# Starting offset on the final-output and token-sum semaphores (`out_made`, `u_made`) and the waits that count them

A Trainium2 kernel in raw Bass, reviewed for correctness before it was run.

## The reference

~~~python
import numpy as np
import jax
import jax.numpy as jnp
def _softmax(x, axis=-1):
    return jax.nn.softmax(x, axis=axis)
def _gelu(x):
    return jax.nn.gelu(x, approximate=True)
def _silu(x):
    return jax.nn.silu(x)
def _sigmoid(x):
    return jax.nn.sigmoid(x)
def _layernorm(x, axis=-1, eps=1e-05):
    m = jnp.mean(x, axis=axis, keepdims=True)
    v = jnp.var(x, axis=axis, keepdims=True)
    return (x - m) / jnp.sqrt(v + eps)
def _scatter_add(tgt, idx, src, axis=0):
    return tgt.at[idx].add(src)
def _segment_sum(src, seg, n):
    return jax.ops.segment_sum(src, seg, n)
kernel_name = 'mk_metaformer_d1_conv_nchw512_r2_c18b30'
def setup_inputs(seed: int=0):
    np.random.seed(seed)
    _w = jnp.asarray
    def _rec_inputs():
        import jax
        import jax.numpy as jnp
        _gk = jax.random.key(seed)
        x = -0.0003929 + 0.9999 * jax.random.normal(jax.random.fold_in(_gk, 1), (8, 256, 32, 32), jnp.float32)
        return x
    x = _rec_inputs()
    def _L0_conv_setup():
        import jax, jax.numpy as jnp
        import numpy as np
        DIM = 8
        EPS_ATT = 1e-15
        BN_EPS = 1e-05
        def conv2d(x, w, groups=1, padding=0):
            return jax.lax.conv_general_dilated(x, w, window_strides=(1, 1), padding=[(padding, padding), (padding, padding)], dimension_numbers=('NCHW', 'OIHW', 'NCHW'), feature_group_count=groups)
        key = jax.random.key(seed)
        ks = jax.random.split(key, 8)
        B, C, H, W = (8, 256, 32, 32)
        TD = 256
        s = lambda k, shape, fan: jax.random.normal(k, shape, jnp.float32) * (1.0 / np.sqrt(fan))
        return {'x': jax.random.normal(ks[0], (B, C, H, W), jnp.float32), 'qkv_w': s(ks[1], (3 * TD, C, 1, 1), C), 'agg_dw_w': s(ks[2], (3 * TD, 1, 5, 5), 25), 'agg_pw_w': s(ks[3], (3 * TD, 3 * TD // (3 * 32), 1, 1), 8), 'proj_w': s(ks[4], (C, 2 * TD, 1, 1), 2 * TD), 'bn_gamma': jnp.ones((C,), jnp.float32), 'bn_beta': jnp.zeros((C,), jnp.float32), 'bn_mean': jax.random.normal(ks[5], (C,), jnp.float32) * 0.1, 'bn_var': jax.random.uniform(ks[6], (C,), jnp.float32, 0.5, 1.5)}
    _L0_conv_all = _L0_conv_setup()
    _L0_conv_in = {k: v for k, v in _L0_conv_all.items() if k in ('qkv_w', 'agg_dw_w', 'agg_pw_w', 'proj_w', 'bn_gamma', 'bn_beta', 'bn_mean', 'bn_var')}
    del _L0_conv_all
    def _L0_ffn_setup():
        import jax, jax.numpy as jnp
        import numpy as np
        N_CONST = 6
        PARTITIONS_OF_6 = [(6,), (5, 1), (4, 2), (4, 1, 1), (3, 3), (3, 2, 1), (3, 1, 1, 1), (2, 2, 2), (2, 2, 1, 1), (2, 1, 1, 1, 1), (1, 1, 1, 1, 1, 1)]
        N_EXPERTS = 6
        TOP_K = 2
        def _partition_weights():
            w = np.zeros((len(PARTITIONS_OF_6), N_EXPERTS), dtype=np.float32)
            for i, partition in enumerate(PARTITIONS_OF_6):
                for j, part in enumerate(partition):
                    if j < N_EXPERTS:
                        w[i, j] = part / N_CONST
            return jnp.asarray(w)
        key = jax.random.key(seed)
        ks = jax.random.split(key, 6)
        B, S, D, F, E, P = (32, 1024, 256, 341, 6, 11)
        scale_in = 1.0 / np.sqrt(D)
        scale_hid = 1.0 / np.sqrt(F)
        return {'x': jax.random.normal(ks[0], (B, S, D), dtype=jnp.float32), 'router_w': jax.random.normal(ks[1], (P, D), dtype=jnp.float32) * scale_in, 'W1': jax.random.normal(ks[2], (E, D, F), dtype=jnp.float32) * scale_in, 'b1': jax.random.normal(ks[3], (E, F), dtype=jnp.float32) * 0.01, 'W2': jax.random.normal(ks[4], (E, F, D), dtype=jnp.float32) * scale_hid, 'b2': jax.random.normal(ks[5], (E, D), dtype=jnp.float32) * 0.01}
    _L0_ffn_all = _L0_ffn_setup()
    _L0_ffn_in = {k: v for k, v in _L0_ffn_all.items() if k in ('router_w', 'W1', 'b1', 'W2', 'b2')}
    del _L0_ffn_all
    return {'x': x, 'L0_conv_qkv_w': _L0_conv_in['qkv_w'], 'L0_conv_agg_dw_w': _L0_conv_in['agg_dw_w'], 'L0_conv_agg_pw_w': _L0_conv_in['agg_pw_w'], 'L0_conv_proj_w': _L0_conv_in['proj_w'], 'L0_conv_bn_gamma': _L0_conv_in['bn_gamma'], 'L0_conv_bn_beta': _L0_conv_in['bn_beta'], 'L0_conv_bn_mean': _L0_conv_in['bn_mean'], 'L0_conv_bn_var': _L0_conv_in['bn_var'], 'L0_ffn_router_w': _L0_ffn_in['router_w'], 'L0_ffn_W1': _L0_ffn_in['W1'], 'L0_ffn_b1': _L0_ffn_in['b1'], 'L0_ffn_W2': _L0_ffn_in['W2'], 'L0_ffn_b2': _L0_ffn_in['b2']}
def reference(x, L0_conv_qkv_w, L0_conv_agg_dw_w, L0_conv_agg_pw_w, L0_conv_proj_w, L0_conv_bn_gamma, L0_conv_bn_beta, L0_conv_bn_mean, L0_conv_bn_var, L0_ffn_router_w, L0_ffn_W1, L0_ffn_b1, L0_ffn_W2, L0_ffn_b2):
    import jax
    import jax.numpy as jnp
    def _L0_conv_ref(x, qkv_w, agg_dw_w, agg_pw_w, proj_w, bn_gamma, bn_beta, bn_mean, bn_var):
        import jax, jax.numpy as jnp
        import numpy as np
        DIM = 8
        EPS_ATT = 1e-15
        BN_EPS = 1e-05
        def conv2d(x, w, groups=1, padding=0):
            return jax.lax.conv_general_dilated(x, w, window_strides=(1, 1), padding=[(padding, padding), (padding, padding)], dimension_numbers=('NCHW', 'OIHW', 'NCHW'), feature_group_count=groups)
        B, _, H, W = x.shape
        qkv = conv2d(x, qkv_w)
        dw_groups = agg_dw_w.shape[0]
        pw_groups = qkv.shape[1] // agg_pw_w.shape[1]
        agg = conv2d(qkv, agg_dw_w, groups=dw_groups, padding=2)
        agg = conv2d(agg, agg_pw_w, groups=pw_groups)
        ms = jnp.concatenate([qkv, agg], axis=1)
        n_h = ms.shape[1] // (3 * DIM)
        t = ms.reshape(B, n_h, 3 * DIM, H * W).transpose(0, 1, 3, 2)
        q = jax.nn.relu(t[..., :DIM])
        k = jax.nn.relu(t[..., DIM:2 * DIM])
        v = t[..., 2 * DIM:]
        v = jnp.concatenate([v, jnp.ones(v.shape[:-1] + (1,), v.dtype)], axis=-1)
        kv = jnp.einsum('bhnd,bhne->bhde', k, v)
        out = jnp.einsum('bhnd,bhde->bhne', q, kv)
        out = out[..., :-1] / (out[..., -1:] + EPS_ATT)
        out = out.transpose(0, 1, 3, 2).reshape(B, n_h * DIM, H, W)
        out = conv2d(out, proj_w)
        inv = jax.lax.rsqrt(bn_var + BN_EPS) * bn_gamma
        out = out * inv[:, None, None] + (bn_beta - bn_mean * inv)[:, None, None]
        return out
    def _L0_ffn_ref(x, router_w, W1, b1, W2, b2):
        import jax, jax.numpy as jnp
        import numpy as np
        N_CONST = 6
        PARTITIONS_OF_6 = [(6,), (5, 1), (4, 2), (4, 1, 1), (3, 3), (3, 2, 1), (3, 1, 1, 1), (2, 2, 2), (2, 2, 1, 1), (2, 1, 1, 1, 1), (1, 1, 1, 1, 1, 1)]
        N_EXPERTS = 6
        TOP_K = 2
        def _partition_weights():
            w = np.zeros((len(PARTITIONS_OF_6), N_EXPERTS), dtype=np.float32)
            for i, partition in enumerate(PARTITIONS_OF_6):
                for j, part in enumerate(partition):
                    if j < N_EXPERTS:
                        w[i, j] = part / N_CONST
            return jnp.asarray(w)
        pw = _partition_weights()
        token_repr = x.mean(axis=1)
        logits = token_repr @ router_w.T
        probs = jax.nn.softmax(logits, axis=-1)
        topk_vals, topk_idx = jax.lax.top_k(probs, TOP_K)
        topk_vals = topk_vals / topk_vals.sum(axis=-1, keepdims=True)
        expert_weights = jnp.einsum('bk,bke->be', topk_vals, pw[topk_idx])
        expert_weights = jnp.where(expert_weights > 1e-06, expert_weights, 0.0)
        h = jax.nn.gelu(jnp.einsum('bsd,edf->ebsf', x, W1) + b1[:, None, None, :], approximate=False)
        out_e = jnp.einsum('ebsf,efd->ebsd', h, W2) + b2[:, None, None, :]
        return jnp.einsum('be,ebsd->bsd', expert_weights, out_e)
    def _gn(v, G=32, eps=1e-05):
        B_, C_, H_, W_ = v.shape
        g = v.reshape(B_, G, C_ // G, H_, W_)
        m = jnp.mean(g, axis=(2, 3, 4), keepdims=True)
        s = jnp.var(g, axis=(2, 3, 4), keepdims=True)
        return ((g - m) / jnp.sqrt(s + eps)).reshape(v.shape)
    def _ln_c(v, eps=1e-06):
        m = jnp.mean(v, axis=1, keepdims=True)
        s = jnp.var(v, axis=1, keepdims=True)
        return (v - m) / jnp.sqrt(s + eps)
    def _ln_t(v, eps=1e-05):
        m = jnp.mean(v, axis=-1, keepdims=True)
        s = jnp.var(v, axis=-1, keepdims=True)
        return (v - m) / jnp.sqrt(s + eps)
    def _to_tokens(v):
        B_, C_, H_, W_ = v.shape
        return v.reshape(B_, C_, H_ * W_).transpose(0, 2, 1)
    def _from_tokens(t, like):
        B_, C_, H_, W_ = like.shape
        return t.transpose(0, 2, 1).reshape(B_, C_, H_, W_)
    x = x + _L0_conv_ref(_ln_c(x), L0_conv_qkv_w, L0_conv_agg_dw_w, L0_conv_agg_pw_w, L0_conv_proj_w, L0_conv_bn_gamma, L0_conv_bn_beta, L0_conv_bn_mean, L0_conv_bn_var)
    t = _to_tokens(x)
    t = t + _L0_ffn_ref(_ln_t(t), L0_ffn_router_w, L0_ffn_W1, L0_ffn_b1, L0_ffn_W2, L0_ffn_b2)
    x = _from_tokens(t, x)
    return x
_drawn_inputs = setup_inputs
def setup_inputs(seed=0):
    import zlib
    import numpy as np
    out = dict(_drawn_inputs(seed))
    spreads = {'L0_conv_bn_gamma': (1.0, 0.6), 'L0_conv_bn_beta': (0.0, 0.1)}
    factors = {'L0_conv_bn_var': 17.264, 'L0_ffn_b1': 8.0, 'L0_ffn_b2': 8.0, 'L0_conv_agg_pw_w': 2.971}
    for name, (base, spread) in spreads.items():
        noise = np.random.default_rng([zlib.crc32(name.encode()), seed]).standard_normal(out[name].shape)
        drawn = base * np.exp(spread * noise) if base else spread * noise
        out[name] = jnp.asarray(drawn.astype(out[name].dtype))
    for name, factor in factors.items():
        out[name] = (out[name] * factor).astype(out[name].dtype)
    return out
~~~

## The kernel before

This version passed the check below.

Parts that the change does not touch are left out, as marked.

~~~python
import numpy as np
from contextlib import ExitStack
import concourse.bass as bass
from concourse import mybir
F32 = mybir.dt.float32
U32 = mybir.dt.uint32
ALU = mybir.AluOpType
ACT = mybir.ActivationFunctionType
AX_X = mybir.AxisListType.X
P = 128
B, C, HH, WW = 8, 256, 32, 32
T = HH * WW
CT = C // P
QKV = 3 * C
QT = QKV // P
DIM = 8
TAPS = 5
E, F = 6, 341
FT = (E * F + P - 1) // P
NP_ = 11
CH = 512
NCH = T // CH
TT = T // P
HG = P // DIM
RD = P + HG
WB = 4
LAG = 2
LN_C_EPS, LN_T_EPS, ATT_EPS, BN_EPS = 1e-6, 1e-5, 1e-15, 1e-5
CENTER = (TAPS // 2) * TAPS + TAPS // 2
TAP_ORDER = [CENTER] + [t for t in range(TAPS * TAPS) if t != CENTER]
PAIR_OPS = 2 * TAPS * TAPS
DW_OPS = QT * TAPS * TAPS
# ... lines 33 to 77 left out
BANKED = ("qkv", "agg", "kv", "stats", "rbc", "att", "back", "tok", "logits", "ffn")
def fills(order):
    return {it: n for n, it in enumerate([it for it in order if it[0] in BANKED])}
def build(nc, x, w_qkv, w_dw, w_pw, w_proj, bn, bn_rows, w_router, w1, b1, w2, b2, parts, out):
    with ExitStack() as ctx:
        def sb(name, shape, dt=F32):
            return ctx.enter_context(nc.sbuf_tensor(name, shape, dt))
        def sem(name):
            return ctx.enter_context(nc.semaphore(name))
# ... lines 87 to 133 left out
        ob = sb("ob", [P, CT])
        acc = ctx.enter_context(nc.psum_tensor("acc", [P, CT, NCH, CH], F32))
        wbk = [ctx.enter_context(nc.psum_tensor(f"wbk{i}", [P, CH], F32)) for i in range(WB)]
        w_loaded = sem("w_loaded")
        x_loaded = sem("x_loaded")
        yr_loaded = sem("yr_loaded")
        w2_loaded = sem("w2_loaded")
        out_stored = sem("out_stored")
        consts_made = sem("consts_made")
        setup_pool = sem("setup_pool")
        col_means = sem("col_means")
        centred = sem("centred")
        bn_root = sem("bn_root")
        setup_dve = sem("setup_dve")
        bank_filled = sem("bank_filled")
        bank_drained = sem("bank_drained")
        squared = [sem(f"squared{i}") for i in range(2)]
        summed = [sem(f"summed{i}") for i in range(2)]
        ln_chain = [sem(f"ln_chain{i}") for i in range(2)]
        diag_made = [sem(f"diag_made{i}") for i in range(2)]
        normed = [sem(f"normed{i}") for i in range(2)]
        taps = sem("taps")
        kvm_made = sem("kvm_made")
        q_relued = sem("q_relued")
        rden_made = sem("rden_made")
        att_scaled = sem("att_scaled")
        projected = sem("projected")
        y_made = sem("y_made")
        u_made = sem("u_made")
        max_made = sem("max_made")
        exp_made = sem("exp_made")
        route = sem("route")
        w2_scaled = sem("w2_scaled")
        ffn_done = sem("ffn_done")
        out_made = sem("out_made")
        ew_chain = sem("ew_chain")
        pool_gate = sem("pool_gate")
        dve_gate = sem("dve_gate")
        ROUTE = 13
        N_W = 11 + HG
        block = ctx.enter_context(nc.Block())
        ORD = {k: schedule(*k) for k in ((1, 0, 0), (1, 0, 1), (1, 1, 1), (0, 1, 1), (0, 1, 0))}
        FIL = {k: fills(o) for k, o in ORD.items()}
        NF = {k: len(f) for k, f in FIL.items()}
        assert all(n % WB == 0 for n in NF.values())
        FULL = (1, 1, 1)
        B1 = NF[1, 0, 0]
        B2 = B1 + NF[1, 0, 1]
        B8 = B2 + (B - 2) * NF[FULL]
        B9 = B8 + NF[0, 1, 1]
        def fill_of_qkv(s_prev_kind, m, c):
            return FIL[s_prev_kind]["qkv", m, c]
        def run_steps(eng, step):
            step((1, 0, 0), 0, 0, 0)
            step((1, 0, 1), 1, 1, B1)
            with eng.Fori(0, (B - 2) // 2) as it:
                step(FULL, it * 2 + 2, 0, it * (2 * NF[FULL]) + B2)
                step(FULL, it * 2 + 3, 1, it * (2 * NF[FULL]) + (B2 + NF[FULL]))
            step((0, 1, 1), B, 0, B8)
            step((0, 1, 0), B + 1, 1, B9)
        @block.sync
        def _(sp):
            for dst, src in ((wq, w_qkv), (wp, w_proj), (w1s, w1)):
                sp.dma_start(dst[:], src.rearrange("(k p) n -> p k n", p=P)).then_inc(w_loaded, 16)
            sp.dma_start(xa[:], x[0].rearrange("(k p) n -> p k n", p=P)).then_inc(x_loaded, 16)
            sp.dma_start(dww[:], w_dw.rearrange("(k p) n -> p k n", p=P)).then_inc(w_loaded, 16)
            sp.dma_start(rws[:], w_router.rearrange("(k p) n -> p k n", p=P)).then_inc(w_loaded, 16)
            sp.dma_start(b2s[:], b2.rearrange("(k p) n -> p k n", p=P)).then_inc(w_loaded, 16)
            sp.dma_start(b1s[:], b1).then_inc(w_loaded, 16)
            sp.dma_start(bnc[:], bn).then_inc(w_loaded, 16)
            sp.dma_start(pws[:], parts.rearrange("p (t n) -> p t n", n=NP_)).then_inc(w_loaded, 16)
            for i in range(2):
                sp.dma_start(tn[:, i, 0:C], bn_rows[i:i + 1, :].to_broadcast([P, C])).then_inc(w_loaded, 16)
            for g in range(HG):
                sp.dma_start(pw[g * DIM:(g + 1) * DIM, :, :], w_pw.rearrange("i (m n) -> i m n", m=QT)
                             ).then_inc(w_loaded, 16)
            sp.dma_start(w2s[:], w2.rearrange("(t p) n -> p t n", p=P)).then_inc(w2_loaded, 16)
            sp.dma_start(yr[:], x[0].rearrange("(k p) n -> p k n", p=P)).then_inc(yr_loaded, 16)
            def load_xa(s):
                sp.wait_ge(normed[0], s * 2)
                sp.dma_start(xa[:], x[bass.ds(s, 1)].rearrange("o (k p) n -> p (o k) n", p=P)
                             ).then_inc(x_loaded, 16)
            def load_w2():
                sp.dma_start(w2s[:], w2.rearrange("(t p) n -> p t n", p=P)).then_inc(w2_loaded, 16)
            def store(j):
                for m in range(CT):
                    sp.wait_ge(out_made, j * CT + (m + 1))
                    sp.dma_start(out[bass.ds(j, 1), m * P:(m + 1) * P].rearrange("o p n -> p (o n)"),
                                 yr[:, m, :]).then_inc(out_stored, 16)
            def load_yr(j):
                sp.wait_ge(out_stored, j * (16 * CT))
                sp.dma_start(yr[:], x[bass.ds(j, 1)].rearrange("o (k p) n -> p (o k) n", p=P)
                             ).then_inc(yr_loaded, 16)
            load_xa(1)
            with sp.Fori(0, B - 2) as j:
                load_xa(j + 2)
                sp.wait_ge(ffn_done, j + 1)
                load_w2()
                store(j)
                load_yr(j + 1)
            sp.wait_ge(ffn_done, B - 1)
            load_w2()
            store(B - 2)
            load_yr(B - 1)
            store(B - 1)
            sp.wait_ge(out_stored, B * CT * 16)
        @block.tensor
        def _(pe):
            pe.wait_ge(w_loaded, 16 * N_W)
            pe.wait_ge(consts_made, 1)
            af = acc[:].rearrange("p a b n -> p (a b) n")
            for n in range(FT * P // CH):
                for k in range(CT):
                    last = nc.tensor.matmul(af[:, n, :], mean_w[:], w1s[:, k, n * CH:(n + 1) * CH],
                                            start=(k == 0), stop=(k == CT - 1))
            for dst, src in ((wbk[0][:, :], lambda k: wq[:, k, 0:CH]),
                             (wbk[1][:, 0:QKV - CH], lambda k: wq[:, k, CH:QKV]),
                             (wbk[2][:, 0:NP_], lambda k: rws[:, k, :])):
                for k in range(CT):
                    last = nc.tensor.matmul(dst, mean_w[:], src(k), start=(k == 0), stop=(k == CT - 1))
            last.then_inc(col_means, 1)
            pe.wait_ge(centred, 1)
            def step(kind, s, par, base):
                j = s - 2
                cur = qkvs[par]
                n = 0
                for it in ORD[kind]:
                    what = it[0]
                    if what == "proj":
                        h = it[1]
                        for c in range(NCH):
                            for m in range(CT):
                                for g in range(2):
                                    if c == 0 and m == 0 and g == 0:
                                        pe.wait_ge(bank_drained, base + (FIL[kind]["back", h, NCH - 1, 1] + 1))
                                        pe.wait_ge(out_made, j * CT)
                                    last = nc.tensor.matmul(acc[:, m, c, :], wp[:, 2 * h + g, m * P:(m + 1) * P],
                                                            ac[:, g, c * CH:(c + 1) * CH],
                                                            start=(h == 1 and g == 0), stop=(h == 0 and g == 1),
                                                            skip_group_check=True)
                        if h == 0:
                            last.then_inc(projected, 1)
                        continue
                    if what not in BANKED:
                        continue
                    if not isinstance(base, int) or base + n - (WB - 1) > 0:
                        pe.wait_ge(bank_drained, base + (n - (WB - 1)))
                    b = wbk[n % WB]
                    n += 1
                    if what == "qkv":
                        m, c = it[1:]
                        if m == 0 and c == 0:
                            pe.wait_ge(normed[0], s * 2 + 2)
                        for k in range(CT):
                            last = nc.tensor.matmul(b[:], wq[:, k, m * P:(m + 1) * P], xn[:, k, c * CH:(c + 1) * CH],
                                                    start=(k == 0), stop=(k == CT - 1))
                    elif what == "agg":
                        m, c = it[1:]
                        jj = s - 2 if m >= 4 else s - 1
                        if c == 0 and m % 2 == 0:
                            pe.wait_ge(taps, jj * DW_OPS + (m // 2 + 1) * PAIR_OPS)
                        if m < 2:
                            last = nc.tensor.matmul(b[:], pw[:, m, :], dwo[:, m, c * CH:(c + 1) * CH],
                                                    start=True, stop=True)
                        else:
                            for i in range(CH // P):
                                o = c * CH + i * P
                                last = nc.tensor.matmul(b[:, i * P:(i + 1) * P], dwo[:, m, o:o + P], pw[:, m, :],
                                                        start=True, stop=True)
                    elif what == "tok":
                        t = it[1]
                        for i in range(4):
                            last = nc.tensor.transpose(b[:, i * P:(i + 1) * P], cur[:, 2 + i, t * P:(t + 1) * P],
                                                       ident[:])
                    elif what == "kv":
                        h, g = it[1:]
                        if g == 0:
                            src = ("agg", 5, NCH - 1) if h else ("tok", TT - 1)
                            pe.wait_ge(bank_drained, base + (FIL[kind][src] + 1))
                        for t in range(TT):
                            last = nc.tensor.matmul(b[:, 0:P + 1], kt[:, t, g, :], vt[:, t, g, 0:P + 1],
                                                    start=(t == 0), stop=(t == TT - 1))
                    elif what == "att":
                        h, t = it[1:]
                        if t == 0:
                            pe.wait_ge(kvm_made, j * 8 + (4 if h else 8))
                            if h == 0:
                                pe.wait_ge(q_relued, j * 2 + 2)
                        for g in range(2):
                            last = nc.tensor.matmul(b[:, g * RD:(g + 1) * RD], qr[:, g, t * P:(t + 1) * P],
                                                    kvm[:, g, :], start=True, stop=True)
                    elif what == "back":
                        h, c, g = it[1:]
                        if g == 0:
                            pe.wait_ge(att_scaled, j * 4 + ((0 if h else 2) + c + 1))
                        for i in range(CH // P):
                            last = nc.tensor.transpose(b[:, i * P:(i + 1) * P], kt[:, c * (CH // P) + i, g, :],
                                                       ident[:])
                    elif what == "stats":
                        L, i = it[1:]
                        jj = s if L == 0 else j
                        src = (0,) if (L == 0 and i == 0) else (1,) if L == 0 else (0, 1)
                        for q in src:
                            pe.wait_ge(summed[L], jj * 2 + (q + 1))
                            data = rb[L][:, :] if q == 0 else (xn if L == 0 else tn)[:, 0, :]
                            for t in range(TT):
                                last = nc.tensor.matmul(b[:, q * TT + t:q * TT + t + 1], data[:, t * P:(t + 1) * P],
                                                        mean_w[:, 0:1], start=True, stop=True)
                    elif what == "rbc":
                        L, c = it[1:]
                        if c == 0:
                            pe.wait_ge(diag_made[L], (s if L == 0 else j) + 1)
                        last = nc.tensor.matmul(b[:], ones[:], rb[L][:, c * CH:(c + 1) * CH], start=True, stop=True)
                    elif what == "logits":
                        pe.wait_ge(u_made, j * 2 + 2)
                        for k in range(CT):
                            last = nc.tensor.matmul(b[:, 0:NP_], us[:, k:k + 1].to_broadcast([P, P]), rws[:, k, :],
                                                    start=(k == 0), stop=(k == CT - 1))
                    elif what == "ffn":
                        f = it[1]
                        c, t = f // FT, f % FT
                        if f == 0:
                            pe.wait_ge(normed[1], j * 2 + 2)
                        for k in range(CT):
                            last = nc.tensor.matmul(b[:], w1s[:, k, t * P:(t + 1) * P], tn[:, k, c * CH:(c + 1) * CH],
                                                    start=(k == 0), stop=(k == CT - 1))
                    last.then_inc(bank_filled, 1)
                    if what == "ffn" and it[1] >= LAG:
                        last = second(kind, j, base, it[1] - LAG)
                if kind[1]:
                    for f in range(NCH * FT - LAG, NCH * FT):
                        last = second(kind, j, base, f)
                    last.then_inc(ffn_done, 1)
            def second(kind, j, base, f):
                c, t = f // FT, f % FT
                pe.wait_ge(bank_drained, base + (FIL[kind]["ffn", f] + 1))
                if c == 0:
                    pe.wait_ge(w2_scaled, j * FT + (t + 1))
                if f == 0:
                    pe.wait_ge(y_made, j * 2 + 2)
                for m in range(CT):
                    last = nc.tensor.matmul(acc[:, m, c, :], w2s[:, t, m * P:(m + 1) * P], hb[:, f % 3, :],
                                            start=(t == 0), stop=(t == FT - 1), skip_group_check=True)
                return last
            run_steps(pe, step)
        @block.scalar
        def _(act):
            act.wait_ge(w_loaded, 16 * N_W)
            act.wait_ge(setup_dve, 2)
            nc.scalar.activation(tn[:, 1, 0:C], tn[:, 1, 0:C], ACT.Sqrt).then_inc(bn_root, 1)
            nc.scalar.activation(bnc[:, 3, :], bnc[:, 3, :], ACT.Sqrt).then_inc(bn_root, 1)
            act.wait_ge(consts_made, 1)
            act.wait_ge(centred, 1)
            def step(kind, s, par, base):
                j = s - 2
                n = 0
                for it in ORD[kind]:
                    what = it[0]
                    if what == "squares":
                        L = it[1]
                        if L == 0:
                            act.wait_ge(x_loaded, s * 16 + 16)
                        for m in range(CT):
                            if L == 1:
                                act.wait_ge(y_made, j * 2 + (m + 1))
                            src, dst = ((xa, xn), (yr, tn))[L]
                            nc.scalar.activation(dst[:, m, :], src[:, m, :], ACT.Square).then_inc(squared[L], 1)
                        continue
                    if what == "relu_q":
                        for g in range(2):
                            nc.scalar.activation(qr[:, g, :], qkvs[par][:, g, :], ACT.Relu).then_inc(q_relued, 1)
                        continue
                    if what == "usum":
                        for m in range(CT):
                            act.wait_ge(normed[1], j * 2 + 2)
                            if m:
                                act.wait_ge(u_made, j * 2 + m)
                            nc.scalar.activation(rb[1][:, :], tn[:, m, :], ACT.Copy, scale=1.0 / T,
                                                 accum_out=us[:, m:m + 1]).then_inc(u_made, 1)
                        continue
                    if what == "exp":
                        act.wait_ge(max_made, j + 1)
                        nc.scalar.activation(ex[:, 0:NP_], lg[:, 0:NP_], ACT.Exp, bias=rt[:, 0:1],
                                             accum_out=rt[:, 1:2]).then_inc(exp_made, 1)
                        nc.scalar.activation(rt[:, 2:4], mx[:, 0:2], ACT.Exp, bias=rt[:, 0:1]).then_inc(exp_made, 1)
                        continue
                    if what not in BANKED:
                        continue
                    act.wait_ge(bank_filled, base + (n + 1))
                    b = wbk[n % WB]
                    n += 1
                    if what == "qkv":
                        m, c = it[1:]
                        if m == 0 and c == 0 and (not isinstance(s, int) or s >= 2):
                            act.wait_ge(taps, s * DW_OPS - DW_OPS)
                            act.wait_ge(q_relued, j * 2 + 2)
                        last = nc.scalar.activation(qkvs[par][:, m, c * CH:(c + 1) * CH], b[:], ACT.Copy)
                    elif what == "agg":
                        m, c = it[1:]
                        tl = slice(c * (CH // P), (c + 1) * (CH // P))
                        bt = b[:].rearrange("p (t n) -> p t n", n=P)
                        if m < 2:
                            last = nc.scalar.activation(qr[:, m, c * CH:(c + 1) * CH], b[:], ACT.Relu)
                        elif m < 4:
                            last = nc.scalar.activation(kt[:, tl, m - 2, :], bt, ACT.Relu)
                        else:
                            last = nc.scalar.activation(vt[:, tl, m - 4, 0:P], bt, ACT.Copy)
                    elif what == "tok":
                        t = it[1]
                        bt = b[:].rearrange("p (a g n) -> p a g n", a=2, g=2)
                        nc.scalar.activation(kt[:, t, :, :], bt[:, 0], ACT.Relu)
                        last = nc.scalar.activation(vt[:, t, :, 0:P], bt[:, 1], ACT.Copy)
                    elif what == "kv":
                        last = nc.scalar.activation(kvr[:, it[2], :], b[:, 0:P + 1], ACT.Copy)
                    elif what == "att":
# ... lines 449 to 463 left out
                        last = nc.scalar.activation(rb[L][:, c * CH:(c + 1) * CH], b[:], ACT.Copy)
                    elif what == "logits":
                        last = nc.scalar.activation(lg[:, 0:NP_], b[:, 0:NP_], ACT.Copy)
                    elif what == "ffn":
                        f = it[1]
                        last = nc.scalar.activation(hb[:, f % 3, :], b[:], ACT.Gelu, bias=b1s[:, f % FT:f % FT + 1])
                    last.then_inc(bank_drained, 1)
            run_steps(act, step)
        @block.gpsimd
        def _(pool):
            chain = [0]
            def after(ins):
                chain[0] += 1
                ins.then_inc(setup_pool, 1)
                pool.wait_ge(setup_pool, chain[0])
            after(nc.gpsimd.memset(ident[:], 0.0))
            after(nc.gpsimd.affine_select(out=ident[:], in_=ident[:], compare_op=ALU.not_equal, fill=1.0, base=0,
                                          pattern=[[-1, P]], channel_multiplier=1))
            for tile, w in ((blk[:].rearrange("p (h i) -> p h i", i=DIM), DIM), (hm[:].unsqueeze(2), 1)):
                after(nc.gpsimd.memset(tile, 1.0))
                after(nc.gpsimd.affine_select(out=tile, in_=tile, compare_op=ALU.is_ge, fill=0.0, base=0,
                                              pattern=[[-DIM, HG], [0, w]], channel_multiplier=1))
                after(nc.gpsimd.affine_select(out=tile, in_=tile, compare_op=ALU.is_ge, fill=0.0, base=DIM - 1,
                                              pattern=[[DIM, HG], [0, w]], channel_multiplier=-1))
            after(nc.gpsimd.memset(mean_w[:], 1.0 / C))
            after(nc.gpsimd.memset(ones[:], 1.0))
            after(nc.gpsimd.memset(mhalf[:], -0.5))
            after(nc.gpsimd.memset(lg[:], -3.0e38))
            after(nc.gpsimd.memset(vt[:, :, :, P:P + 2], 1.0))
            after(nc.gpsimd.iota(iota11[:], pattern=[[1, NP_]], base=0, channel_multiplier=0,
                                 allow_small_or_imprecise_dtypes=True))
            nc.gpsimd.memset(ex[:], 0.0).then_inc(consts_made, 1)
            pool.wait_ge(centred, 1)
            def norm_sums(L, jj, src, dst, kind, base):
                if L == 0:
                    pool.wait_ge(x_loaded, jj * 16 + 16)
                else:
                    pool.wait_ge(y_made, jj * 2 + 2)
                    pool.wait_ge(u_made, jj * 2)
                if L == 0:
                    pool.wait_ge(normed[0], jj * 2)
                nc.gpsimd.tensor_tensor(rb[L][:, :], src[:, 0, :], src[:, 1, :], ALU.add).then_inc(summed[L], 1)
                pool.wait_ge(squared[L], jj * 2 + 2)
                nc.gpsimd.tensor_tensor(dst[:, 0, :], dst[:, 0, :], dst[:, 1, :], ALU.add).then_inc(summed[L], 1)
            def norm_scale(L, jj, eps, kind, base):
                pool.wait_ge(bank_drained, base + (FIL[kind]["stats", L, 1 - L] + 1))
                m, q = st[L][:, 0, :], st[L][:, 1, :]
                nc.gpsimd.tensor_tensor(sv[L][:, 0, :], m, m, ALU.mult).then_inc(ln_chain[L], 1)
                pool.wait_ge(ln_chain[L], jj * 4 + 1)
                nc.gpsimd.tensor_tensor(sv[L][:, 1, :], q, sv[L][:, 0, :], ALU.subtract).then_inc(ln_chain[L], 1)
                pool.wait_ge(ln_chain[L], jj * 4 + 2)
                pool.sem_inc(pool_gate, 1)
                nc.gpsimd.tensor_scalar(sv[L][:, 2, :], sv[L][:, 1, :], 1.0, eps, ALU.mult, ALU.add
                                        ).then_inc(ln_chain[L], 1)
                pool.wait_ge(ln_chain[L], jj * 4 + 3)
                nc.gpsimd.tensor_tensor(sv[L][:, 3, :], sv[L][:, 2, :], mhalf[:], ALU.pow).then_inc(ln_chain[L], 1)
                pool.wait_ge(ln_chain[L], jj * 4 + 4)
                nc.gpsimd.tensor_tensor(rb[L][:].rearrange("p (t n) -> p t n", n=P),
                                        ident[:].unsqueeze(1).to_broadcast([P, TT, P]),
                                        sv[L][:, 3, :].unsqueeze(2).to_broadcast([P, TT, P]),
                                        ALU.mult).then_inc(diag_made[L], 1)
            def norm_apply(L, src, dst, kind, base):
                pool.wait_ge(bank_drained, base + (FIL[kind]["rbc", L, NCH - 1] + 1))
                for m in range(CT):
                    nc.gpsimd.tensor_tensor(dst[:, m, :], src[:, m, :], rb[L][:, :], ALU.mult).then_inc(normed[L], 1)
            def mask_kv(h, kind, base):
                pool.wait_ge(bank_drained, base + (FIL[kind]["kv", h, 1] + 1))
                pool.sem_inc(pool_gate, 1)
                for g in range(2):
                    nc.gpsimd.tensor_tensor(kvm[:, g, 0:P], kvr[:, g, 0:P], blk[:], ALU.mult).then_inc(kvm_made, 1)
                    nc.gpsimd.tensor_scalar(kvm[:, g, P:RD], hm[:], kvr[:, g, P:P + 1], 0.0, ALU.mult, ALU.add
                                            ).then_inc(kvm_made, 1)
            def scale_att(h, j):
                for c in range(NCH):
                    pool.wait_ge(rden_made, j * 4 + ((0 if h else 2) + c + 1))
                    tl = slice(c * (CH // P), (c + 1) * (CH // P))
                    v = kt[:, tl].rearrange("p t g (h i) -> p (t g h) i", i=DIM)
                    r = rden[:, tl].rearrange("p t g h -> p (t g h)").unsqueeze(2).to_broadcast([P, CH // P * 2 * HG, DIM])
                    nc.gpsimd.tensor_tensor(v, v, r, ALU.mult).then_inc(att_scaled, 1)
            def step(kind, s, par, base):
# ... lines 544 to 552 left out
                if has_c:
# ... lines 554 to 558 left out
                    norm_apply(1, yr, tn, kind, base)
                    pool.wait_ge(w2_loaded, j * 16 + 16)
                    pool.wait_ge(route, j * ROUTE + 10)
                    pool.sem_inc(pool_gate, 1)
                    for t in range(FT):
                        nc.gpsimd.tensor_scalar(w2s[:, t, :], w2s[:, t, :], ew[:, 1, t:t + 1], 0.0, ALU.mult, ALU.add
                                                ).then_inc(w2_scaled, 1)
            run_steps(pool, step)
        @block.vector
        def _(dve):
            dve.wait_ge(w_loaded, 16 * N_W)
            nc.vector.tensor_scalar(tn[:, 1, 0:C], tn[:, 1, 0:C], BN_EPS, None, ALU.add).then_inc(setup_dve, 1)
            nc.vector.tensor_scalar(bnc[:, 3, :], bnc[:, 3, :], BN_EPS, None, ALU.add).then_inc(setup_dve, 1)
            dve.wait_ge(consts_made, 1)
            nc.vector.tensor_tensor(pw[:], pw[:], blk[:].unsqueeze(1).to_broadcast([P, QT, P]), ALU.mult
                                    ).then_inc(setup_dve, 1)
            dve.wait_ge(bn_root, 2)
            nc.vector.reciprocal(tn[:, 1, 0:C], tn[:, 1, 0:C]).then_inc(setup_dve, 1)
            nc.vector.reciprocal(bnc[:, 3, :], bnc[:, 3, :]).then_inc(setup_dve, 1)
            dve.wait_ge(setup_dve, 5)
            nc.vector.tensor_tensor(tn[:, 0, 0:C], tn[:, 0, 0:C], tn[:, 1, 0:C], ALU.mult).then_inc(setup_dve, 1)
            nc.vector.tensor_tensor(bnc[:, 0, :], bnc[:, 0, :], bnc[:, 3, :], ALU.mult).then_inc(setup_dve, 1)
            dve.wait_ge(setup_dve, 7)
            nc.vector.tensor_tensor(bnc[:, 2, :], bnc[:, 2, :], bnc[:, 0, :], ALU.mult).then_inc(setup_dve, 1)
            nc.vector.tensor_tensor(wp[:], wp[:], tn[:, 0, 0:C].unsqueeze(1).to_broadcast([P, 2 * CT, C]), ALU.mult
                                    ).then_inc(setup_dve, 1)
            dve.wait_ge(setup_dve, 8)
            nc.vector.tensor_tensor(pbias[:], bnc[:, 1, :], bnc[:, 2, :], ALU.subtract).then_inc(setup_dve, 1)
            dve.wait_ge(col_means, 1)
            af = acc[:].rearrange("p a b n -> p (a b n)")
            for k in range(CT):
                nc.vector.tensor_tensor(w1s[:, k, :], w1s[:, k, :], af, ALU.subtract).then_inc(setup_dve, 1)
                nc.vector.tensor_tensor(wq[:, k, 0:CH], wq[:, k, 0:CH], wbk[0][:], ALU.subtract).then_inc(setup_dve, 1)
                nc.vector.tensor_tensor(wq[:, k, CH:QKV], wq[:, k, CH:QKV], wbk[1][:, 0:QKV - CH], ALU.subtract
                                        ).then_inc(setup_dve, 1)
                nc.vector.tensor_tensor(rws[:, k, :], rws[:, k, :], wbk[2][:, 0:NP_], ALU.subtract
                                        ).then_inc(setup_dve, 1)
            dve.wait_ge(setup_dve, 10 + 4 * CT)
            nc.vector.memset(rt[:], 0.0).then_inc(centred, 1)
            def rden_task(h, c, j, kind, base):
                dve.wait_ge(bank_drained, base + (FIL[kind]["att", h, (c + 1) * (CH // P) - 1] + 1))
                tl = slice(c * (CH // P), (c + 1) * (CH // P))
                nc.vector.reciprocal(rden[:, tl], den[:, tl]).then_inc(rden_made, 1)
            def y_task(j):
                dve.wait_ge(projected, j + 1)
                dve.wait_ge(yr_loaded, j * 16 + 16)
                for m in range(CT):
                    nc.vector.scalar_tensor_tensor(out=yr[:, m, :], in0=acc[:, m].rearrange("p c n -> p (c n)"),
                                                   scalar=pbias[:, m:m + 1], in1=yr[:, m, :],
                                                   op0=ALU.add, op1=ALU.add).then_inc(y_made, 1)
            def max_task(j, kind, base):
                dve.wait_ge(bank_drained, base + (FIL[kind]["logits",] + 1))
                dve.sem_inc(dve_gate, 1)
                nc.vector.max(mx[:], lg[:]).then_inc(route, 1)
                dve.wait_ge(route, j * ROUTE + 1)
                dve.sem_inc(dve_gate, 1)
                nc.vector.max_index(ix[:], mx[:], lg[:]).then_inc(route, 1)
                nc.vector.tensor_scalar(rt[:, 0:1], mx[:, 0:1], -1.0, None, ALU.mult).then_inc(max_made, 1)
            def route_task(j):
                dve.wait_ge(exp_made, j * 2 + 2)
                nc.vector.reciprocal(rt[:, 4:5], rt[:, 1:2]).then_inc(route, 1)
                dve.wait_ge(route, j * ROUTE + 3)
                nc.vector.tensor_scalar(rt[:, 6:8], rt[:, 2:4], rt[:, 4:5], None, ALU.mult, ALU.add,
                                        accum_out=rt[:, 8:9]).then_inc(route, 1)
                nc.vector.tensor_copy(rt[:, 12:14], ix[:, 0:2]).then_inc(route, 1)
                dve.wait_ge(route, j * ROUTE + 5)
                nc.vector.reciprocal(rt[:, 9:10], rt[:, 8:9]).then_inc(route, 1)
                dve.wait_ge(route, j * ROUTE + 6)
                nc.vector.tensor_scalar(rt[:, 10:12], rt[:, 6:8], rt[:, 9:10], None, ALU.mult).then_inc(route, 1)
                dve.wait_ge(route, j * ROUTE + 7)
                for i in range(2):
                    ins = nc.vector.tensor_scalar(wsel[:, i, :], iota11[:], rt[:, 12 + i:13 + i], rt[:, 10 + i:11 + i],
                                                  ALU.is_equal, ALU.mult)
                ins.then_inc(route, 1)
                dve.wait_ge(route, j * ROUTE + 8)
                nc.vector.tensor_tensor(wsel[:, 0, :], wsel[:, 0, :], wsel[:, 1, :], ALU.add).then_inc(route, 1)
                dve.wait_ge(route, j * ROUTE + 9)
            def ew_task(j):
# ... lines 637 to 650 left out
            def final_task(j):
                dve.wait_ge(ffn_done, j + 1)
                dve.wait_ge(route, j * ROUTE + 13)
                for m in range(CT):
                    nc.vector.scalar_tensor_tensor(out=yr[:, m, :], in0=acc[:, m].rearrange("p c n -> p (c n)"),
                                                   scalar=ob[:, m:m + 1], in1=yr[:, m, :],
                                                   op0=ALU.add, op1=ALU.add).then_inc(out_made, 1)
            TASKS = {30: lambda *a: rden_task(1, 0, *a), 33: lambda *a: rden_task(1, 1, *a),
                     56: lambda *a: rden_task(0, 0, *a), 59: lambda *a: rden_task(0, 1, *a),
# ... lines 660 to 720 left out
def kernel(x, L0_conv_qkv_w, L0_conv_agg_dw_w, L0_conv_agg_pw_w, L0_conv_proj_w, L0_conv_bn_gamma, L0_conv_bn_beta,
# ... lines 722 to 752 left out
    args = [nc.dram_tensor(n, a.shape, F32, kind="ExternalInput").ap() for n, a in arrays.items()]
    out = nc.dram_tensor("out", (B, C, T), F32, kind="ExternalOutput").ap()
# ... lines 755 to 758 left out
~~~

## The change

The pipeline's waits "everything from the previous image is finished" on `out_made` and `u_made` used to ask for zero on the first image. The change gives both semaphores a starting credit of `SEED = 2`, posted once by the engine that owns each semaphore at the end of setup. Every wait on them is shifted by the same amount. The first trip then waits on a real increment, and later trips keep their spacing of two increments per image.

~~~diff
--- before.py
+++ after.py
@@ -168,8 +168,9 @@
         out_made = sem("out_made")
         ew_chain = sem("ew_chain")
         pool_gate = sem("pool_gate")
         dve_gate = sem("dve_gate")
+        SEED = 2
         ROUTE = 13
         N_W = 11 + HG
         block = ctx.enter_context(nc.Block())
         ORD = {k: schedule(*k) for k in ((1, 0, 0), (1, 0, 1), (1, 1, 1), (0, 1, 1), (0, 1, 0))}
@@ -216,9 +217,9 @@
             def load_w2():
                 sp.dma_start(w2s[:], w2.rearrange("(t p) n -> p t n", p=P)).then_inc(w2_loaded, 16)
             def store(j):
                 for m in range(CT):
-                    sp.wait_ge(out_made, j * CT + (m + 1))
+                    sp.wait_ge(out_made, j * CT + (SEED + m + 1))
                     sp.dma_start(out[bass.ds(j, 1), m * P:(m + 1) * P].rearrange("o p n -> p (o n)"),
                                  yr[:, m, :]).then_inc(out_stored, 16)
             def load_yr(j):
                 sp.wait_ge(out_stored, j * (16 * CT))
@@ -265,9 +266,9 @@
                             for m in range(CT):
                                 for g in range(2):
                                     if c == 0 and m == 0 and g == 0:
                                         pe.wait_ge(bank_drained, base + (FIL[kind]["back", h, NCH - 1, 1] + 1))
-                                        pe.wait_ge(out_made, j * CT)
+                                        pe.wait_ge(out_made, j * CT + SEED)
                                     last = nc.tensor.matmul(acc[:, m, c, :], wp[:, 2 * h + g, m * P:(m + 1) * P],
                                                             ac[:, g, c * CH:(c + 1) * CH],
                                                             start=(h == 1 and g == 0), stop=(h == 0 and g == 1),
                                                             skip_group_check=True)
@@ -344,9 +345,9 @@
                         if c == 0:
                             pe.wait_ge(diag_made[L], (s if L == 0 else j) + 1)
                         last = nc.tensor.matmul(b[:], ones[:], rb[L][:, c * CH:(c + 1) * CH], start=True, stop=True)
                     elif what == "logits":
-                        pe.wait_ge(u_made, j * 2 + 2)
+                        pe.wait_ge(u_made, j * 2 + (SEED + 2))
                         for k in range(CT):
                             last = nc.tensor.matmul(b[:, 0:NP_], us[:, k:k + 1].to_broadcast([P, P]), rws[:, k, :],
                                                     start=(k == 0), stop=(k == CT - 1))
                     elif what == "ffn":
@@ -383,8 +384,9 @@
             nc.scalar.activation(tn[:, 1, 0:C], tn[:, 1, 0:C], ACT.Sqrt).then_inc(bn_root, 1)
             nc.scalar.activation(bnc[:, 3, :], bnc[:, 3, :], ACT.Sqrt).then_inc(bn_root, 1)
             act.wait_ge(consts_made, 1)
             act.wait_ge(centred, 1)
+            act.sem_inc(u_made, SEED)
             def step(kind, s, par, base):
                 j = s - 2
                 n = 0
                 for it in ORD[kind]:
@@ -406,9 +408,9 @@
                     if what == "usum":
                         for m in range(CT):
                             act.wait_ge(normed[1], j * 2 + 2)
                             if m:
-                                act.wait_ge(u_made, j * 2 + m)
+                                act.wait_ge(u_made, j * 2 + (SEED + m))
                             nc.scalar.activation(rb[1][:, :], tn[:, m, :], ACT.Copy, scale=1.0 / T,
                                                  accum_out=us[:, m:m + 1]).then_inc(u_made, 1)
                         continue
                     if what == "exp":
@@ -498,9 +500,9 @@
                 if L == 0:
                     pool.wait_ge(x_loaded, jj * 16 + 16)
                 else:
                     pool.wait_ge(y_made, jj * 2 + 2)
-                    pool.wait_ge(u_made, jj * 2)
+                    pool.wait_ge(u_made, jj * 2 + SEED)
                 if L == 0:
                     pool.wait_ge(normed[0], jj * 2)
                 nc.gpsimd.tensor_tensor(rb[L][:, :], src[:, 0, :], src[:, 1, :], ALU.add).then_inc(summed[L], 1)
                 pool.wait_ge(squared[L], jj * 2 + 2)
@@ -594,8 +596,9 @@
                 nc.vector.tensor_tensor(rws[:, k, :], rws[:, k, :], wbk[2][:, 0:NP_], ALU.subtract
                                         ).then_inc(setup_dve, 1)
             dve.wait_ge(setup_dve, 10 + 4 * CT)
             nc.vector.memset(rt[:], 0.0).then_inc(centred, 1)
+            dve.sem_inc(out_made, SEED)
             def rden_task(h, c, j, kind, base):
                 dve.wait_ge(bank_drained, base + (FIL[kind]["att", h, (c + 1) * (CH // P) - 1] + 1))
                 tl = slice(c * (CH // P), (c + 1) * (CH // P))
                 nc.vector.reciprocal(rden[:, tl], den[:, tl]).then_inc(rden_made, 1)
~~~

## The check

The check is the build for the chip, then a run in the instruction-level simulator with its race detector on. The run must end, and the outputs must be finite and agree with the reference within bounds. The ways it can end:

A. it passes
B. a data race: two accesses to the same memory (SBUF, PSUM or DRAM) that nothing orders, a PSUM bank conflict among them
C. a semaphore race: a wait that different increments can meet, or an increment or clear that is not ordered with a wait and can change what the wait sees
D. deadlock or hang: instructions wait on each other for ever, whether the build finds the cycle, the simulator stops, or the run times out
E. NaN or inf turns up in an output or on the way
F. wrong values: finite, but they differ from the reference by more than the check allows
G. a read of memory that was never written or still holds another tile's data, or an access out of bounds
H. the build refuses the kernel: no space, an operand or instruction that the hardware rules do not allow, or a check of the builder such as low-precision accumulation
I. the chip stops the program with an error

## The review, before the run

The change moves no data and edits no instruction operand. It adds two sequencer increments and an offset to six waits. What can break is a missed wait, a wrong count, a cycle at the start, or an unclear order between the seed and the later increments.

**`out_made` counts.** DVE posts `dve.sem_inc(out_made, SEED)` once, then `final_task` adds `CT` = 2 per image.
- The projection waits for `j * CT + SEED`. That is 2 at j=0 (seed only), 14 at j=6 (2+12) and 16 at j=7 (2+14). Each value means `final_task(j-1)` has finished reading `acc`.
- The store waits for `j * CT + (SEED + m + 1)`. Image 0 needs 3 and 4; image 7 needs 17 and 18, and the total is 2+16 = 18. No store can start on the seed alone.

**`u_made` counts.** ACT posts 2, then `usum` adds two per image.
- Pool's `norm_sums(1, ...)` waits for `jj * 2 + SEED`, so both `usum` writes to `rb[1]` of the previous image are done before Pool overwrites it.
- ACT's own wait before the second half is `j * 2 + (SEED + m)` with m=1. That is 3 at j=0, reached only by the first half's activation.
- The logits wait for `j * 2 + (SEED + 2)`: 4 at j=0 and 18 at j=7, with a total of 18. Both columns of `us` are written by then.

**Start-up cycle.** The DVE seed follows the memset that raises `centred`; it waits for nothing produced by a pipeline step. ACT posts its seed after `act.wait_ge(centred, 1)`, before `run_steps`. Neither seed depends on the projection, Pool's L=1 sums or a store, so no new cycle appears.

**Order of the seed against later increments.** This is the doubtful part, because each semaphore now takes one sequencer increment and later increments from engine completions.
- For `out_made`, the first `final_task` needs `ffn_done`. PE posts that only after passing the first projection's wait on `out_made >= 2`, which only the seed can meet.
- For `u_made`, the first `usum` needs `normed[1] >= 2`. Pool posts that after `norm_sums(1, 0, ...)` has waited for `u_made >= 2`, again the seed alone.
- The seed is thus ordered before every other increment by a chain of waits as well as by program order. No wait can be met by two alternative sets of increments.

**What the seed publishes.** A sequencer increment does not prove that the preceding `memset(rt[:], 0.0)` has completed. No consumer uses `out_made` for `rt`; the memset has its own `then_inc(centred, 1)`. Before the change, the first-trip waits asked for zero and ordered nothing, so no dependency is lost.

**Waits moved onto another instruction.** ACT's wait on `centred` now stands before a `sem_inc` rather than the first step's work. The sequencer is in order, and the passing code uses the same idiom with `pool_gate` and `dve_gate`.

**Build.** `sem_inc(sem, value)` is already used with 1; here the value is 2. The Trainium skill's page "Trainium Kernel Development and Optimization" gives 1 as the compute-semaphore increment. This one is a standalone semaphore instruction with an explicit amount, so a refusal is possible but unlikely. The waits with a loop variable gain only a constant.

**Numerics, shapes and initialisation.** These are unchanged: no tile, bank, access pattern or arithmetic is touched.

**Least trusted place.** Some lines of the ACT, Pool and DVE bodies are not shown. An unshifted wait on either semaphore there would be two increments too weak and would expose a data race. The dependencies that need these semaphores (`acc`, `yr`, `rb[1]`, `us`) are all covered by the visible shifted waits. `y_task`, `squares` and `final_task` use `projected`, `yr_loaded`, `y_made`, `ffn_done` and `route` instead.

Chances: A 0.89, B 0.02, C 0.04, D 0.02, E 0.002, F 0.005, G 0.003, H 0.015, I 0.005.

Forecast: A

## The result

The version passed the check.

## Which parts matter

Each of these was run through the same check:

- the change without its part at lines 220 to 220 (from `sp.wait_ge(out_made, j * CT + (m + 1))`) of the kernel before: failed with a data race ("RaceCondition: Single-core race (core 0) / READ(yr) without proper synchronization with prior op WRITE(yr) which is DVE instruction #343, but this READ is only synchronized with DVE instructions through #293. The current op is SDMA packets on HWDGE queue of SP (qSPDynamicHW) engines 0,1,2,3,4,5,6,7,8,9,10,11,12,13,14,15 (#33 on engine 0). / Prior Instruction I-5816 : DVE TensorScalarPtr wait:S[route]>=R[DVE_tmp_5813] out=[dt.float32@yr_set:[[2048, 128], [1, 1024]]] in=[dt.float32@acc_set:[[2048, 128], [1, 1024]], dt.float32@ob_set:[[2, 128], [1, 1]], dt.")
- the change without its part at lines 269 to 348 (from `pe.wait_ge(out_made, j * CT)`) of the kernel before: read memory that it had not written, or went out of bounds ("RuntimeError: Attempt to read data for sbuf tensor us (id: 47) accessed memory that's uninitialized")
- the change without its part at lines 502 to 598 (from `pool.wait_ge(u_made, jj * 2)`) of the kernel before: deadlocked ("DeadlockException: Deadlock detected! / simulate(): machine quiescent with 40 timeline(s) still parked — deadlock: /   core 0 I-102: parked on SemWait { wait: SyncWait { sync_type: semaphore, id: 135, ant_name: Some("ffn_done"), wait_mode: sem_ge_reg, wait_value: None, wait_reg: Some("SP_tmp_99") }, receive_overhead_ns: 0 }")

## Why

The change adds a credit of two to two counters and raises the waits on them by two. Two things to check are that each credit arrives before anything that depends on it, and that every wait whose meaning would change is raised.

**The store.** `final_task(j)` writes `yr[:, m, :]` and adds one to `out_made` per `m`. After `final_task(j-1)` the count is 2 + 2j. The store waits for `j * CT + (SEED + m + 1)`, that is 2j + 3 and 2j + 4, which only `final_task(j)` can supply. With the old wait the values are 2j + 1 and 2j + 2, both already met. For image 0 the seed alone meets them. SP's earlier wait on `ffn_done` orders it after PE, not after DVE's final write. The run without line 220's part shows this: a data race between the DMA's read of `yr` and a DVE write taking `acc` and `ob`, which is `final_task`.

**The logits.** PE reads `us`, which ACT's `usum` writes through `accum_out=us[:, m:m + 1]`. The wait `j * 2 + (SEED + 2)` is 4 for image 0, so both columns are done. At the old value of 2 the seed alone meets it. The run without the part at lines 269 to 348 stopped on an uninitialised read of `us`. That part also reverts the projection's wait, and the run stopped on `us`. What the old projection wait would do alone was not run.

**The `out_made` credit.** In PE's step the projection waits for `out_made` inside the loop over `ORD[kind]`; `last.then_inc(ffn_done, 1)` comes after that loop. On DVE, `final_task` waits for `ffn_done` before it can add to `out_made`. With the wait at `j * CT + SEED` and no credit, the first projection waits for 2. PE is then stopped ahead of its first `ffn_done`, and DVE's first `final_task` lies behind that increment. The run without the part at lines 502 to 598, which removes `dve.sem_inc(out_made, SEED)`, deadlocked with a timeline parked on `ffn_done`; that fits this cycle. In the full version DVE posts the credit in setup, ahead of every pipeline task.

**The order of credit and later increments.** The first `final_task` increment needs `ffn_done`, which needs the projection to have seen the credit. ACT posts its credit before `run_steps`. The passing run reported no semaphore race.

**What is not settled.** The same part at lines 502 to 598 lowers Pool's `u_made` wait, and the deadlock hides its effect. That wait may be covered already. Pool first waits for `y_made` of image jj; that follows DVE's wait on `projected`, posted by PE a step after the logits of image jj−1, which waited for both `usum` increments. By this argument an unshifted Pool wait could still be ordered; not run. ACT's part (its credit and its wait `j * 2 + (SEED + m)`) has no run of its own. By count, an unshifted ACT wait would be met before the first half of `usum`, leaving two writes of `rb[1]` on one engine with no wait on the first one's completion between them. A missing ACT credit would hold Pool at 2 before the `normed[1]` that `usum` needs. Neither was run.

## On a chip

The Trainium skill's page "Trainium Kernel Development and Optimization" says that compute semaphores increment by 1, and the code shown before the change uses `sem_inc` only with 1, so whether a standalone increment of 2 behaves the same on a chip rests on nothing shown. The skill's PSUM page says that an increment on a sequencer instruction is no completion signal; by the code shown, nothing takes either seed as proof that earlier engine work has finished.

## The review in hindsight

The forecast was right. The deciding step was the count of each wait against the credit plus two per image, together with the observation that the first `final_task` needs `ffn_done`, which lies behind the projection's wait on the seed. The runs with parts left out fail in ways those counts predict.

One sentence was too broad: "An unshifted wait on either semaphore there would be two increments too weak and would expose a data race." Being two too weak is correct, but the first failure depends on what the wait protects. The store's wait gave a data race, while the run that lowered PE's waits stopped on a read of `us` that had never been written. The review also treated Pool's `u_made` wait as needed, without asking whether `y_made`, `projected` and PE's program order already cover it. It also speaks of six shifted waits, where the diff shifts five.

## What to carry to other kernels

When a semaphore gets a starting credit, list every wait on it on every engine and recompute its value for the first trip: a wait left at its old value is too weak by the size of the credit. Here the credit alone met such waits on the first trip, and the runs above ended in a data race in one place and an uninitialised read in another. Check too that the credit is posted before the first raised wait and by code that does not itself wait on that chain; raised waits without the credit deadlocked. When a left-out part holds two edits, the first failure can leave the effect of the other unknown.
